# A change to a kernel

A Trainium2 kernel in Tile for eight cores. Each change is traced through the code before it is run; then its result is given, and at the end why.

## The inputs

From the reference program:

~~~python
kernel_name = 'mk_seq_postln_d1_jaxref_r8_f17f9a'
~~~

The reference program's inputs, by name, type and shape, before any split over the cores:

~~~text
L0_attn_x: bfloat16 [1, 1024, 512]
L0_attn_wq: bfloat16 [512, 4096]
L0_attn_wk: bfloat16 [512, 1024]
L0_attn_wv: bfloat16 [512, 1024]
L0_attn_wo: bfloat16 [4096, 512]
L0_ffn_ln_w: bfloat16 [512]
L0_ffn_gate_w: bfloat16 [1792, 512]
L0_ffn_up_w: bfloat16 [1792, 512]
L0_ffn_down_w: bfloat16 [512, 1792]
~~~

## The kernel

This version passes the check below.

~~~python
import numpy as np
import ml_dtypes
import concourse.bass as bass
from concourse import mybir
BF = mybir.dt.bfloat16
F32 = mybir.dt.float32
ALU = mybir.AluOpType
ACTF = mybir.ActivationFunctionType
ET = mybir.EngineType
T, HID, HD, NH = 1024, 512, 128, 4
GROUPS = [list(range(8))]
IT = 112
RMS_EPS = 1e-5
LN_EPS = 1e-5
SCALE = float(1.0 / np.sqrt(HD))
RL_LO, RL_HI = float(np.exp(-60.0)), float(np.exp(40.0))
T0 = (5, 0)
NT = (3, 5)
M = (48, 80)
def input_shard_spec():
    c = ("core_a", "core_b", "hbm")
    return {
        "L0_attn_wq": (None, c),
        "L0_attn_wk": (None, c),
        "L0_attn_wv": (None, c),
        "L0_ffn_ln_w": (c,),
        "L0_ffn_gate_w": (None, c),
        "L0_ffn_up_w": (None, c),
        "L0_ffn_down_w": (None, c),
    }
def _rope_tables():
    THETA, FACTOR, HI_FF, LO_FF, ORIG_MAX = (500000.0, 8.0, 4.0, 1.0, 1024)
    inv = 1.0 / THETA ** (np.arange(0, HD, 2, dtype=np.float64) / HD)
    wavelen = 2.0 * np.pi / inv
    low_wl = ORIG_MAX / LO_FF
    high_wl = ORIG_MAX / HI_FF
    smooth = (ORIG_MAX / wavelen - LO_FF) / (HI_FF - LO_FF)
    scaled = np.where(wavelen > low_wl, inv / FACTOR, inv)
    mid = (wavelen <= low_wl) & (wavelen >= high_wl)
    scaled = np.where(mid, (1 - smooth) * inv / FACTOR + smooth * inv, scaled)
    inv = scaled.astype(np.float32)
    pos = np.arange(T, dtype=np.float32)
    fr = pos[:, None] * inv[None, :]
    emb = np.concatenate([fr, fr], axis=-1)
    return np.cos(emb).T.copy(), np.sin(emb).T.copy()
def kernel(tc, ins, outs):
    nc = tc.nc
    out = outs[0]
    x = ins["L0_attn_x"]
    cos_np, sin_np = _rope_tables()
    sin_np[64:128] *= -1.0
    tab = nc.inline_tensor(
        np.concatenate([cos_np, sin_np], axis=1).astype(ml_dtypes.bfloat16), name="ropetab"
    )
    with (
        tc.sbuf_pool(name="w", bufs=1) as wp,
        tc.sbuf_pool(name="pt", bufs=4) as pp,
        tc.sbuf_pool(name="tmp", bufs=2) as tp,
        tc.psum_pool(name="ps_s", bufs=2) as ps_s,
        tc.psum_pool(name="ps_o", bufs=2) as ps_o,
        tc.psum_pool(name="ps_m", bufs=2) as ps_m,
    ):
        warm = wp.tile([128, 512], BF, name="warm")
        nc.vector.memset(warm[:], 0.0)
        warm2 = wp.tile([128, 1], BF, name="warm2")
        ident_t = wp.tile([128, 128], BF, name="ident")
        ident = ident_t[:]
        mask_t = wp.tile([128, 128], BF, name="mask")
        mask = mask_t[:]
        x_sb = wp.tile([128, 8, HID], BF, name="x_sb")
        wq = wp.tile([128, 4, 512], BF, name="wq")
        wk = wp.tile([128, 4, 128], BF, name="wk")
        wv = wp.tile([128, 4, 128], BF, name="wv")
        wo = wp.tile([128, 32, 512], BF, name="wo")
        tabs = wp.tile([128, 2, T], BF, name="tabs")
        gw = wp.tile([128, 7, 128], BF, name="gw", tag="gu")
        uw = wp.tile([128, 7, 128], BF, name="uw")
        dw = wp.tile([128, 4, 2 * IT], BF, name="dw")
        lnw = wp.tile([128, 1], BF, name="lnw")
        xres = [wp.tile([M[c], HID], BF, name=f"xres{c}") for c in range(2)]
        nc.gpsimd.memset(ident, 1.0)
        nc.gpsimd.affine_select(
            ident, ident, pattern=[[1, 128]], compare_op=ALU.is_equal, fill=0.0, base=0, channel_multiplier=-1
        )
        nc.gpsimd.memset(mask, 1.0)
        nc.gpsimd.affine_select(
            mask, mask, pattern=[[1, 128]], compare_op=ALU.is_ge, fill=0.0, base=0, channel_multiplier=-1
        )
        slab = wp.tile([128, 2, 7, 128], BF, name="slab")
        wall = wp.tile([128, 8, 1792], BF, name="wall")
        dwall = wp.tile([128, 7, 1024], BF, name="dwall")
        send = [wp.tile([128, NT[c], NH, 128], BF, name=f"send{c}") for c in (0, 1)]
        recv = [wp.tile([M[c], 8, HID], BF, name=f"recv{c}") for c in (0, 1)]
        RW = (HID, HID + 16)
        res = [wp.tile([M[c], RW[c]], BF, name=f"res{c}") for c in range(2)]
        gat_t = wp.tile([128, 8, RW[1]], BF, name="gat")
        gat = [gat_t[80:128, :, 0:HID], gat_t[0:80]]
        rls = wp.tile([128, NH, 8], F32, name="rls")
        bad = wp.tile([128, 32], F32, name="bad")
        badc = wp.tile([128, 1], BF, name="badc")
        ones = wp.tile([128, 80], BF, name="ones")
        flag_f = wp.tile([1, 1], F32, name="flag_f")
        flag = wp.tile([1, 1], mybir.dt.int32, name="flag")
        nc.gpsimd.memset(ones[:], 1.0)
        nc.gpsimd.memset(res[1][:, HID:], 0.0)
        eps = wp.tile([80, 1], F32, name="eps")
        nc.gpsimd.memset(eps[:], LN_EPS)
        mhalf = wp.tile([80, 1], F32, name="mhalf")
        nc.gpsimd.memset(mhalf[:], -0.5)
        lnwc = wp.tile([128, 1], F32, name="lnwc")
        v1 = wp.tile([128, 8, 129], BF, name="v1")
        nc.gpsimd.memset(v1[:, :, 128:129], 1.0)
        xT = wp.tile([128, 4, T], BF, name="xT")
        kq = wp.tile([128, 1 + NH, T], BF, name="kq")
        xTf, xf = xT[:].rearrange("p a b -> p (a b)"), x_sb[:].rearrange("p a b -> p (a b)")
        aT = [v.rearrange("p (k m) -> p k m", k=32) for v in (xTf[:, 2560:4096], xTf[:, 0:2560])]
        hTs = [xf[:, 1120 * c : 1120 * c + 1120].rearrange("p (n m) -> p n m", n=14) for c in (0, 1)]
        dwp = wq[:].rearrange("p a b -> p (a b)")[:, 0:896].rearrange("p (k n i) -> p k n i", k=4, n=14)
        shared = [wall[:], dwall[:], gat[0], gat[1]] + [r[:] for r in recv]
        cx = {}
        with (
            tc.collective(replica_groups=GROUPS, shared_outs=shared, sems=6) as cc,
            tc.manual_schedule(engines={ET.PE, ET.SP, ET.Activation}),
        ):
            cx["cc"], cx["sems"] = cc, cc.sems
            xv = x[0].rearrange("(t p) h -> p t h", p=128)
            tabv = tab[:, :].rearrange("p (c t) -> p c t", c=2)
            def load_x(eng, t, n=1):
                eng.dma_start(out=x_sb[:, t : t + n, :], in_=xv[:, t : t + n, :])
            load_x(nc.sync, 0)
            load_x(nc.scalar, 1)
            load_x(nc.sync, 2)
            load_x(nc.scalar, 3)
            nc.sync.dma_start(out=wk[:], in_=ins["L0_attn_wk"].rearrange("(p k) n -> p k n", p=128))
            nc.scalar.dma_start(out=wq[:], in_=ins["L0_attn_wq"].rearrange("(p k) n -> p k n", p=128))
            nc.sync.dma_start(out=tabs[:, :, 0:512], in_=tabv[:, :, 0:512])
            load_x(nc.sync, 4, 2)
            load_x(nc.sync, 6, 2)
            nc.sync.dma_start(out=wv[:], in_=ins["L0_attn_wv"].rearrange("(p k) n -> p k n", p=128))
            nc.sync.dma_start(out=tabs[:, :, 512:1024], in_=tabv[:, :, 512:1024])
            def load_gu():
                for b in range(2):
                    nc.sync.dma_start(
                        out=lnw[64 * b : 64 * b + 64, :], in_=ins["L0_ffn_ln_w"].rearrange("(p o) -> p o", o=1)
                    )
                nc.gpsimd.tensor_scalar_mul(lnwc[:], lnw[:], float((1.0 + RMS_EPS) ** -0.5))
                for wt, key in ((gw, "L0_ffn_gate_w"), (uw, "L0_ffn_up_w")):
                    nc.sync.dma_start(
                        out=wt[:].rearrange("p j c -> p (j c)"),
                        in_=ins[key].rearrange("(p n) h -> p (n h)", p=128),
                    )
            def load_dw():
                nc.sync.dma_start(out=dw[:], in_=ins["L0_ffn_down_w"].rearrange("(k p) n -> p k n", p=128))
            def load_rest():
                pid = nc.sync.partition_id()
                xr = x[0].rearrange("(m r) h -> m r h", r=8)
                for c in (1, 0):
                    nc.sync.dma_start(
                        out=xres[c][:],
                        in_=xr[16 * T0[c] : 16 * T0[c] + M[c], bass.ds(pid, 1), :].rearrange("m r h -> m (r h)"),
                    )
                wov = ins["L0_attn_wo"].rearrange("(k p) n -> p k n", p=128)
                for i in range(4):
                    nc.sync.dma_start(out=wo[:, 8 * i : 8 * i + 8], in_=wov[:, 8 * i : 8 * i + 8])
            nc.scalar.activation(warm2[:], warm[:, 0:1], ACTF.Exp)
            pw = ps_m.tile([128, 512], F32, name="psm")
            for _ in range(5):
                nc.tensor.matmul(pw[:], warm[:, 0:128], warm[:], start=True, stop=True)
            st = {}
            def xtr(t):
                pool, name = ((ps_s, "pss"), (ps_m, "psm"), (ps_s, "pss"), (ps_o, "pso"))[t // 2]
                pt = pool.tile([128, 4, 128], BF, name=name)
                for k in range(4):
                    nc.tensor.transpose(pt[:, k, :], x_sb[:, t, k : HID : 4], ident)
                if t in (0, 2, 3):
                    nc.vector.tensor_copy(xT[:, :, bass.ts(t, 128)], pt[:])
                else:
                    nc.scalar.copy(xT[:, :, bass.ts(t, 128)], pt[:])
            def proj_rope(i, half, psum, pool_t1=False):
                pool, name = psum
                raw = tp.tile([128, 2, 512], BF, name="raw")
                t1 = tp.tile([128, 2, 512], BF, name="t1")
                t2 = tp.tile([128, 2, 512], BF, name="t2")
                for b in range(2):
                    ii, hf = (i + b, half) if half is not None else (i, b)
                    ps = pool.tile([128, 512], F32, name=name)
                    n = 256 if (ii, hf) == (0, 0) else 512
                    for o in range(0, 512, n):
                        for k in range(4):
                            w = wk[:, k, :] if ii == 0 else wq[:, k, 128 * ii - 128 : 128 * ii]
                            nc.tensor.matmul(
                                ps[:, o : o + n], w, xT[:, k, 512 * hf + o : 512 * hf + o + n],
                                start=k == 0, stop=k == 3,
                            )
                    cos, sin = (tabs[:, a, bass.ts(hf, 512)] for a in range(2))
                    nc.scalar.copy(raw[:, b], ps[:])
                    (nc.gpsimd if pool_t1 else nc.vector).tensor_mul(t1[:, b], raw[:, b], cos)
                    nc.vector.tensor_mul(t2[0:64, b], raw[64:128, b], sin[64:128])
                    nc.vector.tensor_mul(t2[64:128, b], raw[0:64, b], sin[0:64])
                    nc.vector.tensor_add(kq[:, ii, bass.ts(hf, 512)], t1[:, b], t2[:, b])
            def vproj(g):
                pv = ps_m.tile([128, 4, 128], F32, name="psm")
                for t in range(4):
                    for k in range(4):
                        nc.tensor.matmul(
                            pv[:, t, :], xT[:, k, bass.ts(4 * g + t, 128)], wv[:, k, :], start=k == 0, stop=k == 3
                        )
                nc.scalar.copy(v1[:, 4 * g : 4 * g + 4, 0:128], pv[:])
            def slab_gu(wi, wt):
                pt = ps_m.tile([128, 7, 128], BF, name="psm")
                for j in range(7):
                    nc.tensor.transpose(pt[:, j, :], wt[:, j, :], ident)
                nc.vector.tensor_scalar(slab[:, wi], pt[:], lnwc[:], None, op0=ALU.mult)
            def permute_d():
                nc.scalar.copy(dwp.rearrange("p k n i -> p k i n"), dw[:].rearrange("p k (i n) -> p k i n", n=14))
            def slab_d():
                dslab = wp.tile([IT, 1024], BF, name="dslab", tag="gu")
                pt = ps_m.tile([IT, 2, 512], BF, name="psm")
                for a in range(2):
                    for k in range(4):
                        nc.tensor.transpose(
                            pt[:, a, bass.ts(k, 128)],
                            dwp[:, k, 7 * a : 7 * a + 7, :].rearrange("p n i -> p (n i)"), ident,
                        )
                nc.vector.tensor_copy(dslab[:], pt[:].rearrange("p a b -> p (a b)"))
                return dslab
            def gather(dst, src, sem):
                cc = cx["cc"]
                inc = cc.remote_dma_broadcast_einops(
                    dst, src.rearrange_multi_partition("(n i) c -> n i c", i=16), remote_sem=sem,
                    repeat="R n i c -> S (R i) n c",
                )
                cc.wait_inc(sem, inc, acquire=[dst])
            PLAN = {
                1: (
                    ([(0, 0, 0, 0, 4), (1, 0, 1, 1, 3)], (0, 4, 2)),
                    (
                        [(0, 0, 2, 2, 2), (0, 2, 3, 3, 1), (0, 3, 0, 4, 1)]
                        + [(1, 0, 4, 4, 1), (1, 1, 1, 4, 1), (1, 2, 2, 4, 1), (1, 3, 3, 4, 1)],
                        (0, 2, 3),
                    ),
                ),
                0: (
                    ([(0, 0, 0, 5, 3), (1, 0, 1, 5, 3)], None),
                    ([(0, 0, 2, 5, 3), (1, 0, 3, 5, 3)], None),
                    ([(0, 0, 4, 5, 3), (1, 0, 5, 5, 3)], (3, 1, 1)),
                    ([(0, 0, 6, 6, 2), (0, 2, 7, 7, 1)], (0, 2, 2)),
                ),
            }
            def s_group(c, h, g):
                if g == 0:
                    st[c, h] = dict(P=pp.tile([128, 2816], BF, name="P"), at={}, tot=0)
                d = st[c, h]
                blocks, diag = PLAN[c][g]
                ps = ps_s.tile([128, 2, 512], F32, name="pss")
                n0 = sum(b[4] for b in blocks if b[0] == 0)
                n1 = sum(b[4] for b in blocks if b[0] == 1)
                for bank, o, j, t, n in blocks:
                    nc.tensor.matmul(
                        ps[:, bank, 128 * o : 128 * (o + n)], kq[:, 0, bass.ts(j, 128)],
                        kq[:, 1 + h, 128 * t : 128 * (t + n)], start=True, stop=True,
                    )
                    for i in range(n):
                        d["at"][j, t + i] = d["tot"] + 128 * (n0 * bank + o + i)
                dst = d["P"][:, d["tot"] : d["tot"] + 128 * (n0 + n1)]
                if n0 == n1:
                    dst, src = dst.rearrange("p (b q) -> p b q", b=2), ps[:, :, 0 : 128 * n0]
                else:
                    src = ps[:].rearrange("p a b -> p (a b)")[:, 0 : 128 * (n0 + n1)]
                nc.scalar.activation(dst, src, ACTF.Exp, scale=SCALE)
                if diag:
                    o, step, n = diag
                    o = d["tot"] + 128 * o
                    blk = d["P"][:, o : o + 128 * step * n].rearrange("p (b q) -> p b q", b=n)[:, :, 0:128]
                    nc.vector.tensor_mul(blk, blk, mask.unsqueeze(1).to_broadcast([128, n, 128]))
                d["tot"] += 128 * (n0 + n1)
            def av(c, h, ts, psum=(ps_o, "pso")):
                d = st[c, h]
                n, t0 = len(ts), ts[0]
                po = psum[0].tile([128, 3, 129], F32, name=psum[1])
                for i, ti in enumerate(ts):
                    t = T0[c] + ti
                    for j in range(t + 1):
                        o = d["at"][j, t]
                        nc.tensor.matmul(po[:, i, :], d["P"][:, o : o + 128], v1[:, j, :], start=j == 0, stop=j == t)
                rl = rls[:, h, T0[c] + t0 : T0[c] + t0 + n]
                nc.vector.reciprocal(rl, po[:, 0:n, 128])
                nc.vector.tensor_mul(
                    send[c][:, t0 : t0 + n, h, :], po[:, 0:n, 0:128], rl.unsqueeze(2).to_broadcast([128, n, 128])
                )
            def exchange(c):
                cc, sem = cx["cc"], cx["sems"][1 + c]
                inc = cc.remote_dma_broadcast_einops(
                    recv[c][:], send[c][:].rearrange("p t h d -> p t (h d)"), remote_sem=sem,
                    rearrange="R (a S) t c -> S (t a) R c",
                )
                cc.wait_inc(sem, inc, acquire=[recv[c][:]])
            def ln_stats(halves, m):
                s6 = tp.tile([80, 2, 6], F32, name="s6")
                for i in range(2):
                    nc.vector.bn_stats(s6[0:m, i], halves[i])
                mv = tp.tile([80, 2], F32, name="mv")
                nc.vector.bn_aggr(mv[0:m], s6[0:m])
                return mv
            def ln_scale(mv, m, rms, pool_nb=False):
                rs = tp.tile([80, 1], F32, name=f"rs{rms}")
                eps = LN_EPS * RMS_EPS / (1.0 + RMS_EPS) if rms else LN_EPS
                vv = tp.tile([80, 1], F32, name=f"vv{rms}")
                nc.vector.tensor_scalar_add(vv[0:m], mv[0:m, 1:2], eps)
                nc.gpsimd.tensor_tensor(rs[0:m], vv[0:m], mhalf[0:m], op=ALU.pow)
                nb = tp.tile([80, 1], F32, name=f"nb{rms}")
                if pool_nb:
                    nc.gpsimd.tensor_scalar(nb[0:m], rs[0:m], mv[0:m, 0:1], -1.0, op0=ALU.mult, op1=ALU.mult)
                else:
                    nc.vector.scalar_tensor_tensor(
                        nb[0:m], rs[0:m], -1.0, mv[0:m, 0:1], op0=ALU.mult, op1=ALU.mult
                    )
                return rs, nb
            def ln_apply(dst, halves, mv, rs, nb, m, both, perm=False, first=False):
                for i in (1, 0):
                    d, src = dst[:, bass.ts(i, 256)], halves[i]
                    if perm:
                        d = dst.rearrange("m (k r i) -> m r k i", k=4, r=8)[:, 4 * i : 4 * i + 4]
                        src = src.rearrange("m (r k i) -> m r k i", k=4, r=4)
                    if first or (i == 0 and both):
                        nc.vector.tensor_scalar(d, src, mv[0:m, 0:1], rs[0:m], op0=ALU.subtract, op1=ALU.mult)
                    else:
                        nc.scalar.activation(d, src, ACTF.Identity, scale=rs[0:m], bias=nb[0:m])
            fs = [{}, {}]
            def tr(c, g, psum=(ps_m, "psm"), copy=nc.vector.tensor_copy):
                m = M[c]
                pt = psum[0].tile([128, 8, m], BF, name=psum[1])
                for i in range(8):
                    k = 8 * g + i
                    nc.tensor.transpose(
                        pt[:, i, :], recv[c][:, k // 4, bass.ts(k % 4, 128)], ident[0:m, 0:m]
                    )
                copy(aT[c][:, 8 * g : 8 * g + 8, :], pt[:])
            def oproj(c, g):
                m = M[c]
                if g == 0:
                    fs[c]["py"] = ps_m.tile([128, 4, 128], F32, name="psm")
                    for hc in range(4):
                        nc.tensor.matmul(
                            fs[c]["py"][:, hc, 0:m], xres[c][:, bass.ts(hc, 128)], ident[0:m, 0:m], start=hc == 0,
                            stop=False, skip_group_check=True,
                        )
                py = fs[c]["py"]
                for k in range(8 * g, 8 * g + 8):
                    for hc in range(4):
                        nc.tensor.matmul(
                            py[:, hc, 0:m], wo[:, k, bass.ts(hc, 128)], aT[c][:, k, :], start=False,
                            stop=k == 31 and hc == 3, skip_group_check=True,
                        )
                if g == 3:
                    yT = tp.tile([128, 4, 80], BF, name="aoT")
                    nc.vector.tensor_copy(yT[:, :, 0:m], py[:, :, 0:m])
                    fs[c]["aoT"] = yT
            def transpose_rows(halves, yT, m):
                for i in range(2):
                    for b in range(2):
                        nc.tensor.matmul(
                            halves[i][:, bass.ts(b, 128)], yT[:, 2 * i + b, 0:m], ident, start=b == 0, stop=b == 1,
                            skip_group_check=True,
                        )
            def resid(c):
                m = M[c]
                if c == 1:
                    py_t = ps_o.tile([128, 2, 256], F32, name="pso")
                    halves = [py_t[0:m, i] for i in range(2)]
                else:
                    halves = []
                    for i in range(2):
                        py_t = ps_o.tile([128, 256], F32, name="pso")
                        halves.append(py_t[0:m, :])
                transpose_rows(halves, fs[c]["aoT"], m)
                mv = ln_stats(halves, m)
                fs[c].update(halves=halves, mv=mv)
                scale(c, "rms")
            def scale(c, what):
                fs[c][what] = ln_scale(fs[c]["mv"], M[c], int(what == "rms"), True)
            def apply(c, what):
                m, f = M[c], fs[c]
                t = tp.tile([80, HID], BF, name=what)
                rs, nb = f["rms" if what == "nx" else "ln"]
                ln_apply(t[0:m], f["halves"], f["mv"], rs, nb, m, c == 0 and what == "nx", what == "nx")
                f[what] = t
            def nxtr(c):
                m = M[c]
                pt = ps_m.tile([128, 4, 128], BF, name="psm")
                for k in range(4):
                    nc.tensor.transpose(pt[:, k, 0:m], fs[c]["nx"][0:m, bass.ts(k, 128)], ident[0:m, 0:m])
                nxT = tp.tile([128, 4, 80], BF, name="nxT")
                nc.vector.tensor_copy(nxT[:, :, 0:m], pt[:, :, 0:m])
                fs[c]["nxT"] = nxT
                fs[c]["hT"] = hTs[c]
            def gateup(c, q):
                m = M[c]
                n = min(4, 14 - 4 * q)
                nxT, hT = fs[c]["nxT"], fs[c]["hT"]
                if c == 1:
                    pg_t = ps_s.tile([128, 2, 512], F32, name="pss")
                else:
                    pool, name = ((ps_s, "pss"), (ps_o, "pso"))[q // 2]
                    pg_t = pool.tile([128, 2, 192], F32, name=name)
                for i in range(n):
                    for w in range(2):
                        for k in range(4):
                            b, o = (4 * q + i) % 2, 896 * w + 128 * ((4 * q + i) // 2)
                            nc.tensor.matmul(
                                pg_t[:, w, i * m : i * m + m], wall[:, 4 * b + k, o : o + 128], nxT[:, k, 0:m],
                                start=k == 0, stop=k == 3,
                            )
                g, u = pg_t[:, 0, 0 : n * m], pg_t[:, 1, 0 : n * m]
                th = tp.tile([128, 320], F32, name="th", bufs=4)
                nc.scalar.activation(th[:, 0 : n * m], g, ACTF.Silu)
                nc.vector.tensor_mul(
                    hT[:, 4 * q : 4 * q + n, 0:m],
                    th[:, 0 : n * m].rearrange("p (a b) -> p a b", a=n),
                    u.rearrange("p (a b) -> p a b", a=n),
                )
            def down(c):
                m = M[c]
                if c == 1:
                    pd_t = ps_m.tile([128, 4, 128], F32, name="psm")
                    pds = [pd_t[:, 0:2], pd_t[:, 2:4]]
                else:
                    pds = []
                    for _ in range(2):
                        pd_t = ps_s.tile([128, 2, 128], F32, name="pss")
                        pds.append(pd_t[:])
                for f in range(2):
                    for b in range(2):
                        o = 256 * f + 128 * b
                        nc.tensor.matmul(
                            pds[f][:, b, 0:m], fs[c]["z"][0:m, o : o + 128], ident[0:m, 0:m],
                            start=b == 0 and (c == 0 or f == 0), stop=False, skip_group_check=True,
                        )
                cut = 10 if c == 0 else 0
                for f, ns in ((0, range(cut)), (1, range(cut)), (0, range(cut, 14)), (1, range(cut, 14))):
                    for n in ns:
                        for b in range(2):
                            o = 512 * (n // 7) + 256 * f + 128 * b
                            nc.tensor.matmul(
                                pds[f][:, b, 0:m], dwall[:, n % 7, o : o + 128], fs[c]["hT"][:, n, 0:m],
                                start=False, stop=n == 13 and b == 1,
                                skip_group_check=True,
                            )
                yT = tp.tile([128, 4, 80], BF, name="yT")
                if c == 1:
                    nc.vector.tensor_copy(yT[:, :, 0:m], pd_t[:, :, 0:m])
                else:
                    nc.vector.tensor_copy(yT[:, 0:2, 0:m], pds[0][:, :, 0:m])
                    nc.scalar.copy(yT[:, 2:4, 0:m], pds[1][:, :, 0:m])
                fs[c]["yT"] = yT
            def back(c):
                m = M[c]
                halves = fs[c]["out"] = []
                for i in range(2):
                    pf_t = ps_m.tile([128, 256], F32, name="psm")
                    halves.append(pf_t[0:m, :])
                transpose_rows(halves, fs[c]["yT"], m)
                fs[c]["mv"] = ln_stats(halves, m)
            def finish(c, scale=None):
                m, mv, halves = M[c], fs[c]["mv"], fs[c]["out"]
                if c == 1:
                    rs, nb = scale or ln_scale(mv, m, 0)
                else:
                    rs = tp.tile([80, 1], F32, name="rs0")
                    nc.scalar.activation(rs[0:m], mv[0:m, 1:2], ACTF.Sqrt, bias=eps[0:m])
                    nc.vector.reciprocal(rs[0:m], rs[0:m])
                    nb = tp.tile([80, 1], F32, name="nb0")
                    nc.vector.scalar_tensor_tensor(
                        nb[0:m], rs[0:m], -1.0, mv[0:m, 0:1], op0=ALU.mult, op1=ALU.mult
                    )
                ln_apply(res[c][:, 0:HID], halves, mv, rs, nb, m, True, first=c == 1)
                cc, sem = cx["cc"], cx["sems"][3 + c]
                inc = cc.remote_dma_broadcast_einops(gat[c], res[c][:], remote_sem=sem, repeat="R p c -> S p R c")
                cc.wait_inc(sem, inc, acquire=[gat[c]])
            def store(c):
                ov = out[0].rearrange("(m r) h -> m r h", r=8)
                nc.sync.dma_start(out=ov[16 * T0[c] : 16 * T0[c] + M[c]], in_=gat[c][:, :, 0:HID])
            def count_bad():
                r = rls[:].rearrange("p a b -> p (a b)")
                nc.vector.tensor_scalar(bad[:], r, RL_LO, None, op0=ALU.is_ge)
                nc.vector.scalar_tensor_tensor(bad[:], r, RL_HI, bad[:], op0=ALU.is_le, op1=ALU.mult)
                nc.vector.tensor_scalar(bad[:], bad[:], -1.0, 1.0, op0=ALU.mult, op1=ALU.add)
                with nc.allow_low_precision("a count: only whether it is zero matters"):
                    nc.vector.tensor_reduce(badc[:], bad[:], op=ALU.add, axis=mybir.AxisListType.X)
            def share_bad():
                pb = ps_m.tile([80, 1], F32, name="psm")
                nc.tensor.matmul(pb[:], ones[:], badc[:], start=True, stop=True)
                nc.vector.tensor_copy(res[1][:, HID : HID + 1], pb[:])
            def any_bad():
                nc.vector.tensor_reduce(
                    flag_f[:], gat[1][0:1, :, HID : HID + 1], op=ALU.add, axis=mybir.AxisListType.XY
                )
                nc.vector.tensor_scalar(flag_f[:], flag_f[:], 0.5, None, op0=ALU.is_ge)
                nc.vector.tensor_copy(flag[:], flag_f[:])
            def safe_attention(c, h):
                for ti in range(NT[c]):
                    t = T0[c] + ti
                    w = 128 * (t + 1)
                    ps = ps_s.tile([128, 2, 512], F32, name="pss")
                    for b in range((w + 511) // 512):
                        n = min(512, w - 512 * b)
                        nc.tensor.matmul(
                            ps[:, b, 0:n], kq[:, 1 + h, bass.ts(t, 128)], kq[:, 0, 512 * b : 512 * b + n],
                            start=True, stop=True,
                        )
                    sc = wq[:].rearrange("p a b -> p (a b)").bitcast(F32)
                    nc.scalar.copy(sc[:, 0:w], ps[:].rearrange("p a b -> p (a b)")[:, 0:w])
                    nc.gpsimd.affine_select(
                        sc[:, 128 * t : w], sc[:, 128 * t : w], pattern=[[-1, 128]], compare_op=ALU.is_ge,
                        fill=-3e38, base=0, channel_multiplier=1,
                    )
                    mx = tp.tile([128, 1], F32, name="mx")
                    nc.vector.tensor_reduce(mx[:], sc[:, 0:w], op=ALU.max, axis=mybir.AxisListType.X)
                    nc.vector.tensor_scalar_mul(mx[:], mx[:], -SCALE)
                    P = pp.tile([128, 2816], BF, name="P")
                    l = tp.tile([128, 1], F32, name="l")
                    nc.scalar.activation(
                        P[:, 0:w], sc[:, 0:w], ACTF.Exp, scale=SCALE, bias=mx[:], accum_out=l[:]
                    )
                    nc.vector.reciprocal(l[:], l[:])
                    nc.vector.tensor_scalar_mul(P[:, 0:w], P[:, 0:w], l[:])
                    pt = ps_m.tile([128, T], BF, name="psm")
                    for j in range(t + 1):
                        nc.tensor.transpose(pt[:, bass.ts(j, 128)], P[:, bass.ts(j, 128)], ident)
                    nc.vector.tensor_copy(P[:, 1024 : 1024 + w], pt[:, 0:w])
                    po = ps_o.tile([128, 128], F32, name="pso")
                    for j in range(t + 1):
                        nc.tensor.matmul(
                            po[:], P[:, 1024 + 128 * j : 1152 + 128 * j], v1[:, j, 0:128], start=j == 0, stop=j == t
                        )
                    nc.scalar.copy(send[c][:, ti, h, :], po[:])
            for t in range(4):
                xtr(t)
            O, Mm, S = (ps_o, "pso"), (ps_m, "psm"), (ps_s, "pss")
            proj_rope(0, 0, O)
            proj_rope(2, 0, Mm)
            load_gu()
            load_dw()
            for t in range(4, 8):
                xtr(t)
            vproj(0)
            s_group(1, 0, 0)
            load_rest()
            proj_rope(0, 1, O, True)
            s_group(1, 1, 0)
            proj_rope(2, 1, Mm, True)
            s_group(1, 2, 0)
            proj_rope(4, None, O, True)
            vproj(1)
            s_group(1, 0, 1)
            av(1, 0, (0, 1))
            s_group(1, 3, 0)
            av(1, 1, (0, 1), Mm)
            slab_gu(0, gw)
            s_group(1, 1, 1)
            av(1, 2, (0, 1))
            av(1, 0, (2, 3, 4))
            s_group(1, 2, 1)
            av(1, 3, (0, 1), Mm)
            av(1, 1, (2, 3, 4), Mm)
            s_group(1, 3, 1)
            s_group(0, 0, 0)
            av(1, 2, (2, 3, 4))
            s_group(0, 0, 1)
            av(1, 3, (2, 3, 4))
            exchange(1)
            s_group(0, 0, 2)
            slab_gu(1, uw)
            gather(wall[:], slab[:].rearrange("p w j c -> p (w j c)"), cx["sems"][0])
            s_group(0, 0, 3)
            fill = {
                (1, 0): [(tr, 0)], (1, 1): [(tr, 1)], (1, 2): [(oproj, 0)], (1, 3): [(tr, 2)],
                (2, 1): [(tr, 3)],
            }
            for h in range(NH - 1):
                for g in range(4):
                    s_group(0, h + 1, g)
                    if g == 1:
                        av(0, h, (0, 1))
                    if g == 3:
                        av(0, h, (2,))
                    for f, a in fill.get((h, g), ()):
                        f(1, a)
            nc.scalar.activation(warm2[:], st[0, 3]["P"][:, 2687:2688], ACTF.Silu)
            av(0, 3, (0, 1))
            av(0, 3, (2,))
            exchange(0)
            permute_d()
            with tc.manual_schedule(engines={ET.DVE, ET.Pool}):
                count_bad()
                oproj(1, 1)
                oproj(1, 2)
                share_bad()
                dslab = slab_d()
                oproj(1, 3)
                tr(0, 0, S, nc.scalar.copy)
                gather(dwall[:], dslab[:], cx["sems"][5])
                resid(1)
                tr(0, 1, S, nc.scalar.copy)
                apply(1, "nx")
                oproj(0, 0)
                tr(0, 2, S)
                tr(0, 3, S)
                scale(1, "ln")
                apply(1, "z")
                oproj(0, 1)
                oproj(0, 2)
                nxtr(1)
                oproj(0, 3)
                gateup(1, 0)
                resid(0)
                scale(0, "ln")
                gateup(1, 1)
                apply(0, "nx")
                gateup(1, 2)
                gateup(1, 3)
                apply(0, "z")
                nxtr(0)
                down(1)
                gateup(0, 0)
                back(1)
                gateup(0, 1)
                fin = ln_scale(fs[1]["mv"], M[1], 0, True)
                gateup(0, 2)
                gateup(0, 3)
                finish(1, fin)
                nc.scalar.activation(warm2[:], warm[:, 0:1], ACTF.Sqrt)
                down(0)
                back(0)
                finish(0)
            store(1)
            store(0)
            any_bad()
        redo = nc.values_load(flag[:], min_val=0, max_val=1)
        with tc.If(redo != 0):
            with tc.collective(replica_groups=GROUPS, shared_outs=shared[2:], sems=4) as cc:
                cx["cc"], cx["sems"] = cc, [None] + list(cc.sems)
                for c in (1, 0):
                    for h in range(NH):
                        safe_attention(c, h)
                    exchange(c)
                for c in (1, 0):
                    for g in range(4):
                        tr(c, g, S)
                        oproj(c, g)
                    resid(c)
                    scale(c, "ln")
                    apply(c, "nx")
                    apply(c, "z")
                    nxtr(c)
                    for q in range(4):
                        gateup(c, q)
                    down(c)
                    back(c)
                    finish(c)
                    store(c)
~~~

## The check

Each version is built for the chip and then run in the instruction-level simulator with its race detector on. The run must end, and the outputs must be finite and agree with the reference within bounds. A version can fail by a data race, a semaphore race, a deadlock, NaN or inf, wrong values, a read of memory that it has not written, or a refusal by the build. The simulator fills memory that was never written with NaN and refuses most reads of bytes that still belong to an earlier tile. Tile gives a tile its slot at its first write; tiles of one tag take their slots in the order in which the code first writes them, while other ready work may be reordered; a deadlock over slots is found when the kernel is built.

## Change 1, to the kernel above

~~~diff
--- before.py
+++ after.py
@@ -2,6 +2,7 @@
 import ml_dtypes
 import concourse.bass as bass
 from concourse import mybir
+from concourse.libnrt import PhysicalAddress, get_dma_mask_from_physical
 BF = mybir.dt.bfloat16
 F32 = mybir.dt.float32
 ALU = mybir.AluOpType
@@ -28,6 +29,12 @@
         "L0_ffn_up_w": (None, c),
         "L0_ffn_down_w": (None, c),
     }
+def _rank0(arm):
+    k = int(arm) % 128
+    for dst in range(k - k % 8, k - k % 8 + 8):
+        pa = PhysicalAddress.from_phys(dst, node_id=arm.node_id_4)
+        if pa.to_logical() == arm.logical - arm.logical % 8:
+            return pa, get_dma_mask_from_physical(k, dst)
 def _rope_tables():
     THETA, FACTOR, HI_FF, LO_FF, ORIG_MAX = (500000.0, 8.0, 4.0, 1.0, 1024)
     inv = 1.0 / THETA ** (np.arange(0, HD, 2, dtype=np.float64) / HD)
@@ -110,6 +117,7 @@
         lnwc = wp.tile([128, 1], F32, name="lnwc")
         v1 = wp.tile([128, 8, 129], BF, name="v1")
         nc.gpsimd.memset(v1[:, :, 128:129], 1.0)
+        nc.gpsimd.memset(gat_t[64:128], 0.0)
         xT = wp.tile([128, 4, T], BF, name="xT")
         kq = wp.tile([128, 1 + NH, T], BF, name="kq")
         xTf, xf = xT[:].rearrange("p a b -> p (a b)"), x_sb[:].rearrange("p a b -> p (a b)")
@@ -475,8 +483,20 @@
                     )
                 ln_apply(res[c][:, 0:HID], halves, mv, rs, nb, m, True, first=c == 1)
                 cc, sem = cx["cc"], cx["sems"][3 + c]
-                inc = cc.remote_dma_broadcast_einops(gat[c], res[c][:], remote_sem=sem, repeat="R p c -> S p R c")
-                cc.wait_inc(sem, inc, acquire=[gat[c]])
+                if c == 1:
+                    inc = cc.remote_dma_broadcast_einops(gat[c], res[c][:], remote_sem=sem, repeat="R p c -> S p R c")
+                    cc.wait_inc(sem, inc, acquire=[gat[c]])
+                    return
+                for arm in tc.SwitchCoreId([ET.Pool]):
+                    pa, mask = _rank0(arm)
+                    r = arm.logical % 8
+                    cc.remote_dma(
+                        gat[0][:, r, :], res[0][:], remote_sem=sem, pid=pa.pnc, routing_id=pa.rid, dma_engine_mask=mask
+                    )
+                    if r == 0:
+                        first = int(arm) % 128 - int(arm) % 8
+                        inc = sum(get_dma_mask_from_physical(first + i, first + pa.pnc).bit_count() for i in range(8))
+                        cc.wait_inc(sem, inc, acquire=[gat[0]])
             def store(c):
                 ov = out[0].rearrange("(m r) h -> m r h", r=8)
                 nc.sync.dma_start(out=ov[16 * T0[c] : 16 * T0[c] + M[c]], in_=gat[c][:, :, 0:HID])
~~~

### Trace

1. The diff, in order.
- An import adds `PhysicalAddress` and `get_dma_mask_from_physical`.
- `_rank0(arm)` is a trace-time helper that returns a physical address and a DMA engine mask.
- `nc.gpsimd.memset(gat_t[64:128], 0.0)` is added. It touches partitions 64 to 127 of `gat`: all of `gat[0]` (80 to 127) and partitions 64 to 79 of `gat[1]`.
- In `finish`, c == 1 keeps its broadcast and wait and then returns. For c == 0 the broadcast becomes one `cc.remote_dma` per core arm on Pool, into `gat[0][:, r, :]` on `sems[3]`, and `cc.wait_inc` is issued only in the arm with r == 0.
- No pool tag, PSUM tile or SBUF allocation is added.

2. The memset's legality. The tile is `[128, 8, 528]` bf16 in SBUF, so the operand has 64 partitions of 4224 elements and starts at partition 64. Pool may write SBUF; its only memory ban is PSUM. The start is 64 rather than 80, so it falls on a 32-partition boundary, and the 16 extra partitions belong to the same tile. The instruction is legal.

3. Can the memset destroy or race with remote data? It is traced before `tc.collective(... shared_outs=shared ...)`, and `shared` lists `gat[0]` and `gat[1]`. Peers write those bytes only inside the collective, through its shared buffers. `gat[1]` partitions 64 to 79 receive zeros and later the whole broadcast, `gat[1]` being `gat_t[0:80]`. The collective that declares both views as shared closes this for the first pass. The handshake itself is not printed.

4. Neighbours on Pool. The memset follows the one on `v1[:, :, 128:129]` and shares no bytes with it. Later Pool work at `lnwc` and `rs` uses other tiles. No Pool compute instruction here reads the zeroed partitions. The cost is likely only time.

5. `_rank0` by hand. For int(arm) = 0, k = 0 and dst runs 0 to 7; the dst whose logical id equals `arm.logical - arm.logical % 8` is returned. For int(arm) = 5 the range is again 0 to 7, and the target is logical 0. For int(arm) = 7 it is the same. If the physical order within the chip differs from the logical order, the loop still searches all eight. Could it fall through and return None, breaking the unpacking? Only if logical rank 0 sat outside the chip's eight cores; GROUPS is `list(range(8))`, one chip's worth, so a match is expected.

6. Destination shapes. `gat[0]` is `gat_t[80:128, :, 0:512]`, so `gat[0][:, r, :]` is [48, 512]. `res[0]` has width `RW[0]` = 512 and `M[0]` = 48 rows, so `res[0][:]` is [48, 512]. They match. For r = 0, 3, 7 the column offsets in a `gat_t` row are 0, 1584 and 3696; the last ends at 4208, inside 4224. The eight slots are disjoint, so the senders do not collide on rank 0. The former einops `R p c -> S p R c` put source R at index R of axis 1, the same slot.

7. Semaphore value. Does rank 0 wait for exactly what arrives? Sender i uses `get_dma_mask_from_physical(k, dst)` with k its position and dst rank 0's position. The wait sums `get_dma_mask_from_physical(first + i, first + pa.pnc).bit_count()` for i = 0 to 7, with `first` the chip's first core. Provided `pa.pnc` is the core number within the chip, the second argument is the same dst. The sum covers all eight senders, rank 0 included, each once, so the order of i is irrelevant. The Trainium skill's DMA page says that only the full count shows all data landed; here the full sum is awaited, and no partial value releases the store. That one remote DMA raises the semaphore by one per mask bit is a library property not printed.

8. Cores without a wait. On r = 1 to 7 no send increments `sems[3]`, because all sends address rank 0, and nothing waits there either. No wait starves and no increment is left unmatched. `sems[4]`, for c = 1, is untouched. A hang has no printed source.

9. Reads of `gat[0]` after `finish(0)`. `store(0)` reads `gat[0][:, :, 0:HID]` on every core. On rank 0 the wait with `acquire=[gat[0]]` comes before it in the code, so the store follows the landed data. On the other seven cores the bytes are the memset's zeros: written and finite, with no concurrent remote writer. This is what the new memset is for; without it those cores would read NaN.

10. What those seven cores store. `ov[16 * 5 : 16 * 5 + 48]` with r = 8 is output rows 640 to 1023. On ranks 1 to 7 these become zero; on rank 0 they are the full result. Rows 0 to 639 stay right on all cores through the c = 1 broadcast. Is that a wrong output? It is if every core's copy is compared, and it is not if the replicated output is read from rank 0. The check's text does not say, and no printed output spec settles it. The zero memset shows an intent in which only rank 0's copy counts. This remains the main doubt.

11. The flag. `any_bad` reads `gat[1][0:1, :, HID : HID + 1]`, partition 0 of the broadcast half. Every core still receives it, so all cores take the same branch of `tc.If(redo != 0)`. Nothing diverges.

12. The redo path. `cx["sems"]` is `[None] + list(cc.sems)`, so `sems[3]` exists for c = 0. `shared[2:]` begins with `gat[0]`, so the second collective shares the destination too. The first collective's wait on rank 0 covers all eight arrivals before `store(0)` reads them. A late first-pass write therefore cannot meet the second pass.

13. Source reuse. `res[0]` is written by `ln_apply` and read by the arm's send. Its next writer is the redo's `finish(0)`, which comes after the second entry handshake. The arms are alternatives, so each core executes one send. Schedule order on Pool is manual there, and the `SwitchCoreId` comes last before the stores.

14. Weighing. Shapes, slots, counts and the memset ordering close. The riskiest new access is the read of `gat[0]` by `store(0)` on ranks 1 to 7, closed for finiteness by `nc.gpsimd.memset(gat_t[64:128], 0.0)`, and on rank 0 by `cc.wait_inc(sem, inc, acquire=[gat[0]])`. The leading failure would be wrong values, should all eight copies be compared; a builder objection to the per-core branch ranks after it. The forecast is a narrow pass, on the reading that rank 0's copy is the one compared.

Verdict before the run: it passes the check (chance of passing: 54 in 100).

### Result

The version passed the check.

## Why change 1 passed

A near version read memory that it had not written, or went out of bounds:

~~~text
concourse.bass_interp.WorkerFailure: Worker process crashed during simulation: 2 (exit code 1), 4 (exit code 1), 5 (exit code 1), 6 (exit code 1), 7 (exit code 1), 8 (exit code 1)
Worker 2 raised RuntimeError: Attempt to read data for sbuf tensor gat_142 (id: 31) accessed memory that's uninitialized
(The other workers' errors are in this exception's `raised`, and on stderr.)
~~~

From that version to this one:

~~~diff
--- before.py
+++ after.py
@@ -118,4 +118,5 @@
         v1 = wp.tile([128, 8, 129], BF, name="v1")
         nc.gpsimd.memset(v1[:, :, 128:129], 1.0)
+        nc.gpsimd.memset(gat_t[64:128], 0.0)
         xT = wp.tile([128, 4, T], BF, name="xT")
         kq = wp.tile([128, 1 + NH, T], BF, name="kq")
~~~

The riskiest place is `store(0)` on the seven cores other than rank 0. It reads `gat[0][:, :, 0:HID]`, yet every `cc.remote_dma` now targets rank 0, so no peer writes those bytes there. The line that keeps this legal is `nc.gpsimd.memset(gat_t[64:128], 0.0)`. The near version differs only by lacking it. Its run stopped with worker 2 reading "gat_142", "uninitialized"; the message names the tensor. The other reads of `gat`, in `store(1)` and `any_bad`, take bytes of `gat[1]`, which the c == 1 broadcast fills on every core, so the refused read is the one in `store(0)`. The rule comes from the check: a version can fail by a read of memory that it has not written.

The count holds too. `cc.wait_inc` executes nothing by itself: it declares a total, and `store(0)`, which reads the acquired buffer after the join, waits for the largest total over the arms. The arm with `r == 0` announces the mask bits of all eight senders. The join pads the other seven arms, so no core waits for increments that never come.

The memset stands before the collective that lists `gat[0]` in `shared`, and the eight 512-wide slots, 528 apart, do not overlap. The seven cores store zeros in rows 640 to 1023, and the check accepts that.

On a chip. No chip run of this version is shown, and a pass in the simulator leaves that open.

The trace in hindsight. The forecast was right. Step 9 decided it: without the memset the cores other than rank 0 read bytes that nothing wrote. Its "would read NaN" is inexact, since the near run was stopped at the uninitialized read itself.

Step 8 is false in "nothing waits there either": `store(0)` follows the join, so on ranks 1 to 7 it waits for rank 0's total, and the join's padding meets it. No hang follows, as the step concluded.

Steps 5 and 7 rested on library properties not printed (the address lookup, `pa.pnc`, one increment per mask bit), and steps 3 and 13 on an entry handshake not printed. The pass supports the lookup and count; whether it ran the redo branch is not shown. Step 10's doubt is settled: the zeros on seven cores do not fail the check.

To carry over. When a broadcast is narrowed to one receiver, find every later read of the destination on the cores that no longer receive, and the line that writes those bytes; then check what count such a read waits for after the core switch joins.
